# A change to a kernel

A Trainium2 kernel in raw Bass. Each change is traced through the code before it is run; then its result is given, and at the end why.

## The inputs

From the reference program:

~~~python
kernel_name = 'mk_prb_d1_jaxref_r8_8b0793'
~~~

The reference program's inputs, by name, type and shape:

~~~text
L0_attn_x: float32 [8, 512, 128]
L0_attn_Wq_down: float32 [128, 1024]
L0_attn_Wk_down: float32 [128, 1024]
L0_attn_Wv_down: float32 [128, 1024]
L0_attn_Wq_up_c: float32 [64, 4]
L0_attn_Wq_up_e: float32 [64, 4]
L0_attn_Wk_up_c: float32 [64, 4]
L0_attn_Wk_up_e: float32 [64, 4]
L0_attn_Wv_up: float32 [64, 8]
L0_attn_Wc: float32 [128, 128]
L0_ffn_Wqkv: float32 [6, 128, 3072]
L0_ffn_q_scale: float32 [6, 64]
L0_ffn_k_scale: float32 [6, 64]
L0_ffn_Wo: float32 [6, 1024, 128]
L0_ffn_ln_g: float32 [6, 128]
L0_ffn_ln_b: float32 [6, 128]
L0_ffn_W1: float32 [6, 128, 682]
L0_ffn_b1: float32 [6, 682]
L0_ffn_W2: float32 [6, 341, 128]
L0_ffn_b2: float32 [6, 128]
~~~

## The kernel

This version passes the check below. Parts that the changes do not touch are left out, as marked.

~~~python
import math
from contextlib import ExitStack
import numpy as np
import concourse.bass as bass
from concourse import mybir
F32, F32R, BF16 = mybir.dt.float32, mybir.dt.float32r, mybir.dt.bfloat16
ACT = mybir.ActivationFunctionType
ALU = mybir.AluOpType
AX = mybir.AxisListType
P = 128
B, T, C = 8, 512, 128
TT = T // P
NTOK = B * T
HEADS, DA, LAT = 16, 8, 64
DEPTH, D, WIN = 6, 64, 32
HP = HEADS // 2
# ... lines 17 to 19 left out
MASKED = -1.0e30
# ... lines 21 to 23 left out
def shape_constants():
# ... lines 25 to 31 left out
    power = ((t - T // 2) / (WIN // 2)).astype(f32)
# ... lines 33 to 50 left out
    row, key = np.arange(P), np.arange(2 * WIN)
    q = row % WIN
    ok = (key[None] >= q[:, None]) & (key[None] <= q[:, None] + WIN)
    first = ok & (key[None] >= WIN)
    lmask = np.stack([np.tile(np.where(np.concatenate([m, ok], 1), 0.0, MASKED), (1, HP // 2)) for m in (first, ok)], 1)
    tri = np.where(np.arange(P)[None] <= np.arange(P)[:, None], 0.0, MASKED)
    bf = mybir.dt.np(BF16)
    return {
        "c_rot": rot, "c_crot": crot, "c_lmask": lmask.astype(bf), "c_tri": tri.astype(bf),
# ... lines 60 to 66 left out
def build(nc, ins, out, layers=DEPTH):
    ctx = ExitStack()
    with ctx:
# ... lines 70 to 81 left out
        identb = sb("identb", [P], BF16)
        lmask = sb("lmask", [2, HP * 2 * WIN], BF16)
# ... lines 84 to 88 left out
        wo_bd = sb("wo_bd", [HP, 2, C])
        wvo = sb("wvo", [HEADS, C])
# ... lines 91 to 97 left out
        xs = sb("xs", [WIN + T])
        xwin = sb("xwin", [TT, 2, 4, P], F32R)
        p2 = sb("p2", [2, HP, 2, 2 * WIN], F32R)
        ptT = sb("ptT", [2, HP, P], F32R)
        ssq, lnb, rn = sb("ssq", [2, 2, 16]), sb("lnb", [2, 2, 16]), sb("rn", [2, 2, 16])
        smax, ssum, srec = sb("smax", [2, HP]), sb("ssum", [2, HP]), sb("srec", [2, HP])
# ... lines 104 to 113 left out
        ysb = take(2, 8, HEADS * WIN)
        sqb, t12 = take(4, 512), take(2, 2, 512)
        qn = take(4, 512)
        dd, pT = take(2, 512), take(2, 512)
        xw = take(TT, 2, C)
        qbd = take(2, HP, 4, 2, WIN)
        kT = take(HP, WIN + T)
# ... lines 121 to 123 left out
        wqk_raw, wv_raw = take(2 * INNER), take(HP, C)
# ... lines 125 to 130 left out
        assert at[0] <= AREA - 4096 - HP * (WIN + T)
# ... lines 132 to 146 left out
        wd = area[:, NTOK:NTOK + 3 * HP * P].rearrange("p (a b c) -> p a b c", a=3, b=HP)
        xtok = area[:, 0:NTOK].rearrange("p (n c) -> p n c", c=C)
        lx = xn_all.rearrange("p (b t) -> p b t", t=T)
        final = area[:, AREA - 2 * NTOK:AREA].rearrange("p (s b t c) -> p s b t c", s=2, b=B, t=TT)
        lnm, lnv, lnr = sb("lnm", [NTOK // P]), sb("lnv", [NTOK // P]), sb("lnr", [NTOK // P])
        mlp = p2[:, :, :, :, :].rearrange("p a b c d -> p (a b c d)").rearrange("p (s e t) -> p s e t", s=2, e=2)
        mlp_hi, mlp_lo = mlp[:, 0], mlp[:, 1]
        split_qk = mlp
        stacks = xwin[:, :, :, :, :].rearrange("p a b c d -> p (a b c d)").rearrange("p (s g t) -> p s g t", s=2, g=4)
        qm = xwin[:, :, :, :, :].rearrange("p a b c d -> p (a b c d)").rearrange("p (n x t) -> p n x t", n=4, x=2)
        stack_q = wqk_hi[:, :].rearrange("p (g t) -> p g t", g=4)
        stack_k = wqk_lo[:, :].rearrange("p (g t) -> p g t", g=4)
        mrows = ptT[:, :, 0:2, :]
        xs_hi, xs_lo = xwin[:, :, 0, 0, :], xwin[:, :, 1, 0, :]
        chunks = [stacks[:, i // 4, i % 4, :] for i in range(8)]
        chunks += [ptT[:, i // 2, 4 * (i % 2):4 * (i % 2) + 4, :].rearrange("p a b -> p (a b)") for i in range(4)]
        uu_hi = [chunks[0:3], chunks[3:6]]
        uu_lo = [chunks[6:9], chunks[9:12]]
# ... lines 165 to 171 stand in the diff
            "ln0_mean", "ln0_sq", "ln0_rstd", "ln0_x", "xn_tr", "xT_ready", "xs_zero",
            "rows_set", "rows_out0", "rows_out1", "qk_out", "mx_out", "v32_zero", "v32_set", "nmx_zero", "c_proj", "c_half", "c_rope", "c_split",
            "stack_q0", "stack_q1", "stack_q2", "stack_q3", "stack_k0", "stack_k1", "stack_k2", "stack_k3", "qm_ready", "v_mm", "v_half",
            "rows_read", "rows_read_act", "c_s1", "c_mt", "c_mh", "mrow0", "mrow1", "mrow2", "mrow3",
            "c_s2", "c_exp", "c_sel", "c_pv", "c_perm", "c_inv", "c_yraw", "yT_ready", "ca_mm", "res_in", "ca_out",
            "kT_zero", "w_split", "w_split_h", "w_split_a", "rots_ready", "wvo_mm", "wvo_ready", "xs_part", "xs_lower", "xs_high", "xs_ready",
            "proj", "sq", "rotd", "ssq", "ssq_raw", "guard_set", "ln_part", "rn", "add", "qn", "tr", "ev", "score",
            "smax", "sub", "masked", "exp", "ssum", "srec", "pn", "pt", "ptev", "yy", "yev",
            "xwt", "xwev", "oo", "xupd",
            "lx", "lx_zero", "lmean", "ldif", "lsq", "lvar", "lln", "lrs", "xn", "bias", "b1_ready", "mhi", "mlo", "gate", "gelu", "aa",
            "uu", "uh", "ul", "w2_split", "down", "mx",
            "f_in", "f_tr", "f_sum", "f_out",
        )}
        block = ctx.enter_context(nc.Block())
# ... lines 186 to 193 left out
        def behind(t, i, part, lag):
            s = t - lag
            if (part == 0 and s < 0) or (part == 2 and s >= 2 * TT):
                return None
            return s % TT, i + s // TT
# ... lines 199 to 224 left out
        def rows_banks(*op):
            first = 2 * (turn[op] % 2)
            return banks[:, first:first + 2, :]
# ... lines 228 to 231 left out
        def _(sp):
# ... lines 233 to 235 left out
            for dst, name in ((ident, "c_id"), (identb, "c_idb"), (tri, "c_tri"), (krows, "c_rows"), (perm, "c_perm"), (avg, "c_avg")):
                sp.dma_start(dst[:, :], ins[name]).then_inc(S["const"], 16)
            sp.dma_start(lmask[:, :, :], ins["c_lmask"]).then_inc(S["const"], 16)
# ... lines 239 to 318 left out
        def _(pe):
            def mm(o, a, b, start=True, stop=True):
                return nc.tensor.matmul(o, a, b, start=start, stop=stop, skip_group_check=True)
            def split3(o, a_hi, a_lo, b_hi, b_lo):
                mm(o, a_hi, b_hi, True, False)
                mm(o, a_hi, b_lo, False, False)
                return mm(o, a_lo, b_hi, False, True)
            pe.wait_ge(S["const"], 9 * 16)
            for b in range(B):
                if b == 4:
                    pe.wait_ge(S["c_weights"], 8 * 16)
                    for i, (up, n) in enumerate(((upq, 16), (upk, 16), (upv, 8))):
                        for hp in range(HP):
                            m = mm(ps[4 + i][:, hp * 2 * n:(hp + 1) * 2 * n], wd[:, i, hp, :],
# ... lines 333 to 337 left out
                for t in range(TT):
                    m = nc.tensor.transpose(ps[b % 4][:, t * P:(t + 1) * P], xtok[:, b * TT + t, :], ident[:, :])
# ... lines 340 to 347 left out
            def project_causal(a, side):
                o = free_banks("rope", a, side)
                for i in range(2):
                    mm(o[:, i, :], wcomb[:, 2 * side + i, :], xT[:, a * T:(a + 1) * T]).then_inc(S["c_proj"], 1)
            def causal_values(a):
                o = free_banks("v", a)
                for t in range(TT):
                    m = mm(o[:, 0, t * P:(t + 1) * P], xT[:, a * T + t * P:a * T + (t + 1) * P], wcomb[:, 4, :])
# ... lines 356 to 360 left out
            def move_sums(a, j):
                o = free_banks("perm", a, j)
                pe.wait_ge(S["c_yraw"], 2 * a + j + 1)
                mm(o[:, 0, :], perm, yraw).then_inc(S["c_perm"], 1)
            def causal_out(a):
                o = free_banks("out", a)
                pe.wait_ge(S["yT_ready"], 2 * a + 2)
                for t in range(TT):
                    mm(o[:, 0, t * P:(t + 1) * P], yT[:, 0, t * P:(t + 1) * P], wc[:, 0, :], True, False)
                    m = mm(o[:, 0, t * P:(t + 1) * P], yT[:, 1, t * P:(t + 1) * P], wc[:, 1, :], False, True)
                m.then_inc(S["ca_mm"], 1)
            def rows_of_scores(n, u):
# ... lines 373 to 377 left out
                keys, queries = (qt + 1) * P, slice(qt * P, (qt + 1) * P)
                low, high = slice(0, 64), slice(64, P)
                for g, rows in ((0, low), (1, high)):
                    mm(o[:, g, 0:keys], qm[rows, n % 4, x, queries], stack_k[rows, hg, 0:keys], True, False)
                for g, rows in ((0, low), (1, high)):
                    mm(o[:, g, queries], identb[rows, :], tri[rows, :], False, False)
                for g, rows in ((0, low), (1, high)):
                    mm(o[:, g, queries], identb2[rows, :], tri2[rows, :], False, True).then_inc(S["c_s1"], 1)
            def columns_of_scores(n, p):
# ... lines 387 to 390 left out
                o = ps[4 + 2 * p % 3], ps[4 + (2 * p + 1) % 3]
                low, high = slice(0, 64), slice(64, P)
                blocks = (((0, 0),), ((1, 0),), ((2, 0), (3, 2 * P)))[T_]
                for kt, c0 in blocks:
                    for g, rows in ((0, low), (1, high)):
                        m = mm(o[g][:, c0:c0 + T - kt * P], stack_k[rows, hg, kt * P:(kt + 1) * P], qm[rows, n % 4, x, kt * P:T],
                               c0 == 0, True)
                        if kt == blocks[-1][0]:
                            m.then_inc(S["c_s2"], 1)
            def weigh_causal(n):
# ... lines 401 to 405 left out
                for kt in range(TT):
                    pe.wait_ge(S["c_sel"], 4 * n + kt + 1)
                    e, c0 = ((et0, 0), (et1, 0), (et2, 0), (et2, 2 * P))[kt]
                    for r in range(4):
                        m = mm(ps[7][32 * r:32 * r + 32, kt * P:T], v32[:, a % 2, (kt * 4 + r) * 2 + hg // 2, hg % 2, :],
                               e[:, n % 2, r, c0:c0 + T - kt * P], hg % 2 == 0 and kt == 0, hg % 2 == 1 and kt == 3)
# ... lines 412 to 451 left out
            with pe.Fori(0, layers) as l:
                def mean(b):
# ... lines 454 to 456 left out
                    mm(ps[b % 4][:, :], avg[:, :], lx[:, b, :]).then_inc(S["lmean"], 1)
                def variance(b):
# ... lines 459 to 461 left out
                    mm(ps[4 + b % 4][:, :], avg[:, :], lx[:, b, :]).then_inc(S["lvar"], 1)
                pe.wait_ge(S["gelu"], l * (3 * B))
                def step(t, i, part):
                    def g_of(bt):
                        return l * B + bt
                    def join_weights():
# ... lines 468 to 474 left out
                        for j in range(2):
                            hp = 2 * t + j
                            m = mm(mbank[:, j * 256:(j + 1) * 256], wv_raw[:, hp, :],
                                   wo_bd[:, hp, :, :].rearrange("p a b -> p (a b)"))
                        m.then_inc(S["wvo_mm"], 1)
                    def project(c):
                        if not (v := behind(t, i, part, 0)):
                            return
                        tt, bt = v
                        if c == 0:
                            pe.wait_ge(S["xs_ready"], g_of(bt) * 4 + tt + 1)
                        if part == 0 and t == 0:
                            pe.wait_ge(S["w_split"], 8 * l + 2 * c + 2)
                        g = g_of(bt) * 16 + (4 * tt + c)
                        pe.wait_ge(S["sq"], g)
                        pe.wait_ge(S["rotd"], g)
                        w = slice(c * 512, (c + 1) * 512)
                        split3(pj[c % 2][:, :], xs_hi[:, tt, :], xs_lo[:, tt, :], wqk_hi[:, w], wqk_lo[:, w])\
                            .then_inc(S["proj"], 1)
                    def turn_qk(c):
                        if not (v := behind(t, i, part, 1)):
                            return
                        tt, bt = v
                        g = g_of(bt) * 16 + (4 * tt + c)
                        pe.wait_ge(S["qn"], g + 7)
                        if c == 3:
# ... lines 501 to 527 stand in the diff
                            return
                        tt, bt = v
# ... lines 530 to 537 stand in the diff
                        if not (v := behind(t, i, part, lag)):
                            return
                        tt, bt = v
                        m_ = g_of(bt) * 8 + 2 * tt + wp
                        pe.wait_ge(S["ptev"], m_ + 1)
                        pe.wait_ge(S["xwev"], g_of(bt) * 4 + tt + 1)
                        pe.wait_ge(S["yev"], m_)
                        for part_ in range(2):
                            cols = slice(256 * part_, 256 * part_ + 256)
                            for w2_ in range(2):
                                keys = slice(64 * w2_, 64 * w2_ + 64)
                                m = mm(ybank[w2_][:, cols], xw[keys, tt, wp, :], pT[keys, wp, cols])
                                if part_:
                                    m.then_inc(S["yy"], 1)
                    def windows():
                        if not (v := behind(t, i, part, 1)):
                            return
                        tt, bt = v
                        g = g_of(bt) * 4 + tt
                        pe.wait_ge(S["ev"], g * 4 + 3)
                        for wp in range(2):
                            m = nc.tensor.transpose(rbank[:, wp * P:(wp + 1) * P], xs[:, tt * P + wp * WIN:(tt + 1) * P + wp * WIN],
                                                    ident[:, :])
                        m.then_inc(S["xwt"], 1)
                    def project_out(wp):
                        for lag, k in OUT_PARTS[wp]:
                            v = behind(t, i, part, lag)
                            if not v or v[0] % 2 == 0:
                                continue
                            tt, bt = v
                            hf = tt // 2
                            if k == 0:
# ... lines 570 to 576 stand in the diff
                    if part == 2 and t == LAG + 2 * TT - 1:
                        pe.wait_ge(S["rotd"], (l + 1) * (16 * B) + 1)
                        pe.wait_ge(S["sq"], (l + 1) * (16 * B) + 1)
                        pe.wait_ge(S["ev"], (l + 1) * (16 * B))
                        pe.wait_ge(S["masked"], (l + 1) * (8 * B))
                        for b in range(4):
                            mean(b)
# ... lines 584 to 595 stand in the diff
                pipeline(pe, step)
                for b in range(4):
                    if b == 3:
                        pe.wait_ge(S["xupd"], (l + 1) * (2 * B))
                    variance(b)
                    mean(b + 4)
                for b in range(4, B):
                    variance(b)
                pe.wait_ge(S["ldif"], (l + 1) * B)
                pe.wait_ge(S["w1_loaded"], (l + 1) * 16)
                pe.wait_ge(S["w_loaded2"], (l + 1) * (9 * 16))
                for c, (f0, fn) in enumerate(FCH):
                    for j, f in ((c, f0), (3 + c, FF + f0)):
                        m = mm(ps[3][0:fn, j:j + 1], w1[:, f:f + fn], lng[:, 1:2])
                m.then_inc(S["bias"], 1)
                def down(n, e):
                    pe.wait_ge(S["ul"], n * 3 + 3)
                    pe.wait_ge(S["mx"], n - 1 if e else n)
                    for c, (f0, fn) in enumerate(FCH):
                        mm(ps[6 + e][:, :], w2_hi[0:fn, c, :], uu_hi[e][c][0:fn], c == 0, False)
                        mm(ps[6 + e][:, :], w2_hi[0:fn, c, :], uu_lo[e][c][0:fn], False, False)
                        m = mm(ps[6 + e][:, :], w2_lo[0:fn, c, :], uu_hi[e][c][0:fn], False, c == 2)
                    m.then_inc(S["down"], 1)
                def mlp_pair(n0, first):
                    for e in range(2):
                        n = n0 + e
                        pe.wait_ge(S["mlo"], n + 1)
                        for c, (f0, fn) in enumerate(FCH):
                            pe.wait_ge(S["gelu"], (n - 1) * 3 + c + 1 if not first or e else n * 3)
                            f = slice(FF + f0, FF + f0 + fn)
                            split3(ps[c][0:fn, :], w1_hi[:, f], w1_lo[:, f], mlp_hi[:, e, :], mlp_lo[:, e, :])\
                                .then_inc(S["gate"], 1)
                        pe.wait_ge(S["uu"], n * 3)
                        for c, (f0, fn) in enumerate(FCH):
                            if first and e == 0:
# ... lines 631 to 634 left out
                            f = slice(f0, f0 + fn)
                            split3(ps[3 + c][0:fn, :], w1_hi[:, f], w1_lo[:, f], mlp_hi[:, e, :], mlp_lo[:, e, :])\
                                .then_inc(S["aa"], 1)
                        if e and first:
                            pe.wait_ge(S["lln"], (l + 1) * B)
                            pe.wait_ge(S["w2_split"], 2 * l + 2)
                        if e or not first:
# ... lines 642 to 649 left out
            for b in range(B):
                pe.wait_ge(S["mx"], (layers - 1) * B + (b + 1 if b < 6 else B))
                for t in range(TT):
                    c0 = b * T + t * P
                    m = nc.tensor.transpose(ps[b][:, t * P:(t + 1) * P], xT[:, c0:c0 + P], ident[:, :])
                m.then_inc(S["f_tr"], 1)
        @block.scalar
        def _(act):
            def copy(o, i):
                return nc.scalar.activation(o, i, ACT.Copy)
            nc.scalar.preload_act_table_set("natural_log_exp_and_others")
            act.wait_ge(S["eps_set"], 1)
            def turned_tokens(b):
                act.wait_ge(S["xn_tr"], b + 1)
                copy(xT[:, b * T:(b + 1) * T], ps[b % 4][:, :]).then_inc(S["xT_ready"], 1)
            for q in range(4):
# ... lines 666 to 671 left out
                tiles = slice(8 * q, 8 * q + 8)
# ... lines 673 to 682 left out
            for i in range(2):
                act.wait_ge(S["wcomb_mm"], i + 1)
                src = ps[4 + i][:, 0:256].rearrange("p (h s d) -> p h s d", h=HEADS, s=2)
                for s in range(2):
                    copy(wcomb[:, 2 * i + s, :].rearrange("p (h d) -> p h d", h=HEADS), src[:, :, s, :])\
                        .then_inc(S["wcomb_ready"], 1)
            act.wait_ge(S["wcomb_mm"], 3)
            copy(wcomb[:, 4, :].rearrange("p (r g d) -> p g r d", r=4, g=4),
                 ps[6][:, 0:128].rearrange("p (g r d) -> p g r d", g=4, r=4)).then_inc(S["wcomb_ready"], 1)
            for side in range(2):
                copy(split_qk[:, side, 0, :], krows[:, side:side + 1].to_broadcast([P, T])).then_inc(S["rows_set"], 1)
            def exp_pair(n, p):
# ... lines 695 to 699 left out
                for g in range(2):
                    act.wait_ge(S["c_s2"], 12 * n + 2 * p + g + 1)
                    nc.scalar.activation((et0, et1, et2)[T_][:, n % 2, 2 * g + x, :], ps[4 + (2 * p + g) % 3][:, 0:w], ACT.Exp)\
                        .then_inc(S["c_exp"], 1)
            def heads_of_max(n):
# ... lines 705 to 707 left out
                copy(mrows[0:32, n % 2, 0, :], rows_banks("max", n)[0:32, 0, 0:P]).then_inc(S["c_mh"], 1)
            def weighed_causal(a, j):
                act.wait_ge(S["c_pv"], 4 * (4 * a + 2 * j + 2))
                need(act, "yT_ready", 2 * a + j)
                copy(yraw, ps[7][:, :]).then_inc(S["c_yraw"], 1)
# ... lines 713 to 718 left out
            def heads_of_turned(a, side):
# ... lines 720 to 722 left out
                copy(split_qk[:, side, 0, :], ra[:, side, :]).then_inc(S["c_split"], 1)
            def values_out(a):
# ... lines 725 to 728 left out
                copy(v32[:, a % 2, :, 0, 0:DA], cols[:, :, 0, :]).then_inc(S["v_half"], 1)
                act.wait_ge(S["v_half"], a + 1)
                copy(v32[:, a % 2, :, 1, 2 * DA:3 * DA], cols[:, :, 1, :]).then_inc(S["rows_read_act"], 1)
# ... lines 732 to 753 left out
            def heads_of_weights(l):
                act.wait_ge(S["w_loaded"], (l + 1) * (5 * 16))
                for c in range(4):
                    w = slice(c * 512, (c + 1) * 512)
                    copy(wqk_hi[:, w], wqk_raw[:, w]).then_inc(S["w_split_h"], 1)
# ... lines 759 to 761 left out
            with act.Fori(0, layers) as l:
                def heads_of_tokens(tt, bt):
                    g = (l * B + bt) * 4 + tt
                    act.wait_ge(S["xs_part"], g + 1)
                    c0 = WIN + tt * P
                    copy(xs_hi[:, tt, :], xs[:, c0:c0 + P]).then_inc(S["xs_high"], 1)
# ... lines 768 to 771 left out
                def step(t, i, part):
                    def g_of(bt):
                        return l * B + bt
                    def joined_weights():
# ... lines 776 to 778 left out
                        copy(wvo[:, 4 * t:4 * t + 4, :], mbank[:, :].rearrange("p (a b) -> p a b", a=4))\
                            .then_inc(S["wvo_ready"], 1)
                    def square(c):
                        if not (v := behind(t, i, part, 0)):
                            return
                        tt, bt = v
                        g = g_of(bt) * 16 + (4 * tt + c)
                        act.wait_ge(S["proj"], g + 1)
                        act.wait_ge(S["ssq_raw"], g + 1 - c % 2)
                        nc.scalar.activation(sqb[:, c, :], pj[c % 2][:, :], ACT.Square).then_inc(S["sq"], 1)
                    def norms(lag, half):
                        if not (v := behind(t, i, part, lag)):
                            return
                        tt, bt = v
                        n = (g_of(bt) * 4 + tt) * 2 + half
# ... lines 794 to 800 left out
                        act.wait_ge(S["qn"], (g_of(bt) * 16 + 4 * tt + 2 * half))
                        nc.scalar.activation(rn[:, tt % 2, half, :], lnb[:, tt % 2, half, :], ACT.Exp, scale=-0.5)\
                            .then_inc(S["rn"], 1)
                    def turned_qk(c):
                        if not (v := behind(t, i, part, 1)):
                            return
                        tt, bt = v
                        act.wait_ge(S["tr"], g_of(bt) * 16 + (4 * tt + c) + 4)
                        if part == 0 and t == 1:
                            act.wait_ge(S["kT_zero"], 1)
                        if c == 0:
                            act.wait_ge(S["score"], (g_of(bt) * 4 + tt) * 2)
                        src = rbank[:, :].rearrange("p (j w q) -> p j w q", j=4, w=4)
                        if c < 2:
                            for h2 in range(2):
                                r = slice(64 * h2, 64 * h2 + 64)
                                m = copy(qbd[r, tt % 2, 4 * c:4 * c + 4, :, h2, :], src[r])
                        else:
                            m = copy(kT[:, 4 * (c - 2):4 * (c - 2) + 4, WIN + tt * P:WIN + (tt + 1) * P],
                                     rbank[:, :].rearrange("p (j q) -> p j q", j=4))
                        m.then_inc(S["ev"], 1)
                    def exp(lag, wp):
                        if not (v := behind(t, i, part, lag)):
                            return
                        tt, bt = v
                        act.wait_ge(S["sub"], g_of(bt) * 8 + 2 * tt + wp + 1)
                        nc.scalar.activation(dd[:, wp, :], dd[:, wp, :], ACT.Exp).then_inc(S["exp"], 1)
                    def mask_ahead(lag, wp):
                        if not (v := behind(t, i, part, lag)):
                            return
# ... lines 831 to 837 stand in the diff
                        tt, bt = v
# ... lines 839 to 845 stand in the diff
                        tt, bt = v
                        m_ = g_of(bt) * 8 + 2 * tt + wp
                        act.wait_ge(S["yy"], m_ * 2 + 4)
                        act.wait_ge(S["oo"], g_of(bt) * 2 + tt // 2)
                        pairs_of_windows = ysb[:, tt // 2, 4 * (tt % 2):4 * (tt % 2) + 4, :].rearrange("p (a b) n -> p b a n", b=2)
                        copy(pairs_of_windows[:, wp, :, :], banks[:, 5:7, :]).then_inc(S["yev"], 1)
                    def windows():
                        if not (v := behind(t, i, part, 1)):
                            return
                        tt, bt = v
                        g = g_of(bt) * 4 + tt
                        act.wait_ge(S["xwt"], g + 1)
                        if not (part == 0 and t - 1 < TT):
                            act.wait_ge(S["yy"], g * 4 - 10)
                        copy(xw[:, tt, :, :], rbank[:, 0:256].rearrange("p (w c) -> p w c", w=2)).then_inc(S["xwev"], 1)
                    for wp in range(2):
# ... lines 862 to 873 stand in the diff
                        turned_qk(2 * wp + 1)
                    joined_weights()
                    if part == 2 and t == LAG + 2 * TT - 1:
                        for b in range(4):
                            square_tokens(b)
                heads_of_tokens(0, 0)
                heads_of_tokens(1, 0)
                pipeline(act, step)
                def inverse_deviation(b):
                    act.wait_ge(S["lvar"], l * B + b + 1)
                    nc.scalar.activation(lrs[:, b, :], ps[4 + b % 4][:, :], ACT.Ln, bias=eps[:, :]).then_inc(S["lln"], 1)
                    act.wait_ge(S["lln"], l * B + b + 1)
                    nc.scalar.activation(lrs[:, b, :], lrs[:, b, :], ACT.Exp, scale=-0.5).then_inc(S["lrs"], 1)
                for b in range(4):
                    inverse_deviation(b)
                    square_tokens(b + 4)
                    if b == 1:
                        act.wait_ge(S["w1_loaded"], (l + 1) * 16)
                        act.wait_ge(S["mx"], l * B)
                        copy(w1_hi[:, :], w1).then_inc(S["w_split_a"], 1)
# ... lines 894 to 897 left out
                for c, (f0, fn) in enumerate(FCH):
                    m = copy(w2_hi[0:fn, c, :], w2[0:fn, c, :])
# ... lines 900 to 902 left out
                def heads_of_values(n, e, first=False):
                    for c, (f0, fn) in enumerate(FCH):
                        act.wait_ge(S["uu"], n * 3 + c + 1)
                        if c == 0 and not first:
                            act.wait_ge(S["down"], n - 1)
                        copy(uu_hi[e][c][0:fn], uu[0:fn, e, c, :]).then_inc(S["uh"], 1)
                def gates(n, e):
                    for c, (f0, fn) in enumerate(FCH):
# ... lines 911 to 913 left out
                        nc.scalar.activation(gg[0:fn, e, c, :], ps[c][0:fn, :], ACT.Gelu,
                                             bias=b1[0:fn, 3 + c:4 + c]).then_inc(S["gelu"], 1)
                for e in range(2):
                    if e:
                        heads_of_values(l * B, 0, first=True)
                    act.wait_ge(S["xn"], l * B + 3 * e + 3)
                    for c, (f0, fn) in enumerate(FCH):
                        act.wait_ge(S["gate"], (l * B + e) * 3 + c + 1)
                        nc.scalar.activation(gg[0:fn, e, c, :], ps[c][0:fn, :], ACT.Gelu,
# ... lines 923 to 931 left out
        def _(dve):
            tt_, ts_ = nc.vector.tensor_tensor, nc.vector.tensor_scalar
            def bc(v, shape, axis):
                return v.unsqueeze(axis).to_broadcast(shape)
# ... lines 936 to 939 left out
            for name, n in (("sq", 1), ("rotd", 1), ("ssq_raw", 3), ("add", 1), ("tr", 3), ("score", 2), ("yy", 2),
# ... lines 941 to 950 left out
            for q in range(4):
                tiles = slice(8 * q, 8 * q + 8)
                dve.wait_ge(S[f"xload{q}"], 16)
                nc.vector.tensor_reduce(lnm[:, tiles], xtok[:, tiles, :], AX.X, ALU.add).then_inc(S["ln0_mean"], 1)
# ... lines 955 to 964 left out
            def rope(a, side):
# ... lines 966 to 968 left out
                tt_(ra[:, side, :], o[:, 0, :], crot[:, 2 * side, :], ALU.mult).then_inc(S["c_half"], 1)
                dve.wait_ge(S["c_proj"], a * 4 + 2 * side + 2)
                dve.wait_ge(S["c_half"], a * 2 + side + 1)
                tt_(rb_[:, side, :], o[:, 1, :], crot[:, 2 * side + 1, :], ALU.mult).then_inc(S["rows_read"], 1)
            def maxima(n, u):
# ... lines 974 to 977 left out
                nc.vector.tensor_reduce(nmx[:, n % 2, 0:16].rearrange("p (g x t) -> p g x t", g=2, t=TT)[:, :, x, qt],
                                        rows_banks("unit", n, u)[:, :, 0:(qt + 1) * P], AX.X, ALU.max, negate=True)\
                    .then_inc(S["rows_read"], 1)
            def rests_of_max(n):
                dve.wait_ge(S["c_mh"], n + 1)
                tt_(mrows[0:32, n % 2, 1, :], rows_banks("max", n)[0:32, 0, 0:P], mrows[0:32, n % 2, 0, :].bitcast(F32), ALU.subtract)\
                    .then_inc(S["rows_read"], 1)
            def causal_sum(a):
                dve.wait_ge(S["ca_mm"], a + 1)
                dve.wait_ge(S["res_in"], (a + 1) * 16)
                tt_(xres[:, 1, :, :], rows_banks("out", a)[:, 0, :].rearrange("p (t c) -> p t c", t=TT), xres[:, 0, :, :], ALU.add)\
# ... lines 989 to 1011 left out
            nc.vector.memset(xs[:, 0:WIN + 1], 0.0).then_inc(S["xs_zero"], 1)
            def prepare_weights(l):
                dve.wait_ge(S["w_loaded"], (l + 1) * (5 * 16))
                for c in range(4):
                    w = slice(c * 512, (c + 1) * 512)
                    dve.wait_ge(S["w_split_h"], 4 * l + c + 1)
                    tt_(wqk_lo[:, w], wqk_raw[:, w], wqk_hi[:, w].bitcast(F32), ALU.subtract).then_inc(S["w_split"], 2)
                for s in range(2):
                    for u in range(2):
                        m = tt_(rots[:, :, s, u, :], rot[:, :, s, u, :], bc(qks[:, s, u, :], [P, TT, D], 1), ALU.mult)
# ... lines 1022 to 1024 left out
            with dve.Fori(0, layers) as l:
                def deviation(b):
                    dve.wait_ge(S["lmean"], l * B + b + 1)
                    dve.wait_ge(S["lx"], l * B + b + 1)
                    tt_(ld[:, b, :], lx[:, b, :], ps[b % 4][:, :], ALU.subtract).then_inc(S["ldif"], 1)
# ... lines 1030 to 1032 left out
                def step(t, i, part):
                    def g_of(bt):
                        return l * B + bt
                    def rotate(c):
                        if not (v := behind(t, i, part, 0)):
                            return
                        tt, bt = v
                        g = g_of(bt) * 16 + (4 * tt + c)
# ... lines 1041 to 1043 left out
                        src = bc(pj[c % 2][:, :].rearrange("p (h d) -> p h d", h=8), [P, 2, 8, D], 1)
                        tt_(t12[:, c % 2, :, :].rearrange("p u (h d) -> p u h d", h=8), src,
                            bc(rots[:, tt, s, :, :], [P, 2, 8, D], 2), ALU.mult).then_inc(S["rotd"], 1)
                    def square_sums(half):
                        if not (v := behind(t, i, part, 0)):
                            return
                        tt, bt = v
                        g = g_of(bt) * 16 + (4 * tt + 2 * half)
                        dve.wait_ge(S["sq"], g + 3)
                        dve.wait_ge(S["ln_part"], g_of(bt) * 8 + 2 * tt + half)
                        nc.vector.tensor_reduce(ssq[:, tt % 2, half, :], sqb[:, 2 * half:2 * half + 2, :].rearrange("p c (h d) -> p (c h) d", h=8), AX.X, ALU.add)\
                            .then_inc(S["ssq_raw"], 2)
                    def shift(wp):
                        if not (v := behind(t, i, part, 2)):
                            return
# ... lines 1059 to 1070 stand in the diff
                        tt, bt = v
                        m_ = g_of(bt) * 8 + 2 * tt + wp
                        dve.wait_ge(S["exp"], m_ + 1)
                        d3 = dd[:, wp, :].rearrange("p (h k) -> p h k", h=HP)
                        nc.vector.tensor_reduce(ssum[:, wp, :], d3, AX.X, ALU.add).then_inc(S["ssum"], 1)
                        dve.wait_ge(S["ssum"], m_ + 1)
                        nc.vector.reciprocal(srec[:, wp, :], ssum[:, wp, :]).then_inc(S["srec"], 1)
                    def shift_early():
                        if part == 2 and t == LAG + 2 * TT - 2:
                            dve.wait_ge(S["oo"], (l + 1) * (2 * B))
                            dve.wait_ge(S["xupd"], (l + 1) * (2 * B) - 2)
                            nc.vector.memset(lx[64:128, :, 0:1], 0.0).then_inc(S["lx_zero"], 1)
                            dve.wait_ge(S["lx_zero"], l + 1)
                            for b in range(B - 1):
                                shift_tokens(b)
                    def update():
                        v = behind(t, i, part, LAG)
# ... lines 1088 to 1090 left out
                        hf = tt // 2
                        dve.wait_ge(S["oo"], g_of(bt) * 2 + hf + 2)
                        dst = xT[:, bass.ds(bt * T + hf * 256, 256)]
                        tt_(dst, mbank[:, 0:256], dst, ALU.add).then_inc(S["xupd"], 1)
                    if part == 2 and t == LAG + 2 * TT - 1:
                        dve.wait_ge(S["pt"], (l + 1) * (8 * B) + 2)
                        dve.wait_ge(S["tr"], (l + 1) * (16 * B) + 3)
                        dve.wait_ge(S["xwev"], (l + 1) * (4 * B))
# ... lines 1099 to 1115 left out
                def first_split(e):
# ... lines 1117 to 1120 left out
                    tt_(mlp_lo[:, e, :], src, mlp_hi[:, e, :].bitcast(F32), ALU.subtract).then_inc(S["mlo"], 1)
# ... lines 1122 to 1125 left out
                for b in range(B):
                    if b + 5 < B:
                        deviation(b + 5)
                    if b == 2:
                        dve.wait_ge(S["w_split_a"], 2 * l + 1)
                        tt_(w1_lo[:, :], w1, w1_hi[:, :].bitcast(F32), ALU.subtract).then_inc(S["w_split_a"], 1)
# ... lines 1132 to 1135 left out
                    if b == 5:
                        dve.wait_ge(S["bias"], l + 1)
                        added = ps[3][:, 0:6].rearrange("p (s c) -> p s c", s=2)
                        biases = b1[:, :].rearrange("p (s c) -> p s c", s=2)
                        last = FCH[2][1]
                        tt_(biases[:, :, 0:2], added[:, :, 0:2], biases[:, :, 0:2], ALU.add).then_inc(S["b1_ready"], 1)
                        tt_(biases[0:last, :, 2], added[0:last, :, 2], biases[0:last, :, 2], ALU.add).then_inc(S["b1_ready"], 1)
                dve.wait_ge(S["w2_split"], 2 * l + 1)
                for c, (f0, fn) in enumerate(FCH):
                    m = tt_(w2_lo[0:fn, c, :], w2[0:fn, c, :], w2_hi[0:fn, c, :].bitcast(F32), ALU.subtract)
                m.then_inc(S["w2_split"], 1)
                def split_tokens(n, first, e):
                    dve.wait_ge(S["aa"], (n - 1) * 3)
                    src = xn_all[:, bass.ds(first * T, T)]
                    nc.vector.tensor_copy(mlp_hi[:, e, :], src).then_inc(S["mhi"], 1)
                    dve.wait_ge(S["mhi"], n + 1)
                    tt_(mlp_lo[:, e, :], src, mlp_hi[:, e, :].bitcast(F32), ALU.subtract).then_inc(S["mlo"], 1)
                def gated(n, e, c):
# ... lines 1154 to 1156 left out
                    nc.vector.scalar_tensor_tensor(uu[0:fn, e, c, :], ps[3 + c][0:fn, :], b1[0:fn, c:c + 1],
                                                   gg[0:fn, e, c, :], ALU.add, ALU.mult).then_inc(S["uu"], 1)
                def add_result(n, batch, e):
                    dve.wait_ge(S["down"], n + 1)
                    dst = xT[:, bass.ds(batch * T, T)]
                    nc.vector.scalar_tensor_tensor(dst, ps[6 + e][:, :], lng[:, 2:3], dst, ALU.add, ALU.add)\
# ... lines 1163 to 1180 left out
            for b in range(B):
                dve.wait_ge(S["f_tr"], b + 1)
                tt_(final[:, 1, b, :, :], ps[b][:, :].rearrange("p (t c) -> p t c", t=TT), final[:, 0, b, :, :], ALU.add)\
                    .then_inc(S["f_sum"], 1)
        @block.gpsimd
        def _(pool):
# ... lines 1187 to 1198 left out
            def causal_part(n, kt):
                pool.wait_ge(S["c_exp"], 12 * n + (4, 8, 12, 12)[kt])
                e, c0 = ((et0, 0), (et1, 0), (et2, 0), (et2, 2 * P))[kt]
                diagonal = e[:, n % 2, :, c0:c0 + P]
# ... lines 1203 to 1208 left out
            def rests_of_turned(a, side):
                pool.wait_ge(S["c_split"], 4 * a + 2 * side + 1)
                nc.gpsimd.tensor_tensor(split_qk[:, side, 1, :], ra[:, side, :], split_qk[:, side, 0, :].bitcast(F32), ALU.subtract)\
# ... lines 1212 to 1240 left out
            nc.gpsimd.memset(qbd.rearrange("p a b c d e -> p (a b c d e)"), 0.0)
            nc.gpsimd.memset(kT[:, :, 0:WIN], 0.0).then_inc(S["kT_zero"], 1)
            pool.wait_ge(S["xs_zero"], 1)
            with pool.Fori(0, layers) as l:
                def load_tile(tt, bt, again):
# ... lines 1246 to 1249 left out
                    c0, base = WIN + tt * P, bt * T + tt * P
                    late = 1 if tt == 0 else 0
                    lower, upper = xs[0:64, c0:c0 + P], xs[64:128, c0 + late:c0 + P]
                    x_lower, x_upper = xT[0:64, bass.ds(base, P)], xT[64:128, bass.ds(base - 1 + late, P - late)]
                    pt_(lower, x_lower, xs[0:64, 0:1].to_broadcast([64, P]), ALU.subtract).then_inc(S["xs_lower"], 1)
                    pool.wait_ge(S["xs_lower"], g + 1)
                    pt_(upper, x_upper, xs[64:128, 0:1].to_broadcast([64, P - late]), ALU.subtract).then_inc(S["xs_part"], 1)
                    pool.wait_ge(S["xs_part"], g + 1)
                def rests_of_tile(tt, bt):
                    g = (l * B + bt) * 4 + tt
                    c0 = WIN + tt * P
                    pool.wait_ge(S["xs_high"], g + 1)
                    pt_(xs_lo[:, tt, :], xs[:, c0:c0 + P], xs_hi[:, tt, :].bitcast(F32), ALU.subtract)\
                        .then_inc(S["xs_ready"], 1)
                def step(t, i, part):
                    def g_of(bt):
                        return l * B + bt
                    def load_next():
                        if v := behind(t, i, part, -2):
                            tt, bt = v
                            pool.wait_ge(S["add"], (g_of(bt) * 4 + tt) * 4 - 4)
                            load_tile(*v, not (part == 0 and t + 2 < TT))
                    def add(c):
                        if not (v := behind(t, i, part, 0)):
                            return
                        tt, bt = v
                        g = g_of(bt) * 16 + (4 * tt + c)
# ... lines 1277 to 1282 left out
                    def scale(lag, c):
                        if not (v := behind(t, i, part, lag)):
                            return
                        tt, bt = v
                        g = g_of(bt) * 16 + (4 * tt + c)
                        half = c // 2
                        pool.wait_ge(S["rn"], g_of(bt) * 8 + (2 * tt + half + 1))
# ... lines 1290 to 1293 left out
                    def normalise(lag, wp):
                        if not (v := behind(t, i, part, lag)):
                            return
                        tt, bt = v
                        m_ = g_of(bt) * 8 + 2 * tt + wp
                        pool.wait_ge(S["srec"], m_ + 1)
                        pt_(dd[:, wp, :].rearrange("p (h k) -> p h k", h=HP),
                            dd[:, wp, :].rearrange("p (h k) -> p h k", h=HP),
                            srec[:, wp, :].unsqueeze(2).to_broadcast([P, HP, 64]), ALU.mult).then_inc(S["pn"], 1)
                    for wp in range(2):
# ... lines 1304 to 1310 left out
                        if wp == 0 and not (part == 0 and t == 0) and (v := behind(t, i, part, -1)):
# ... lines 1312 to 1320 left out
                with pool.Fori(0, B // 2) as j:
                    for e in range(2):
                        n = l * B + 2 * j + e
                        for c, (f0, fn) in enumerate(FCH):
                            pool.wait_ge(S["uh"], n * 3 + c + 1)
                            pt_(uu_lo[e][c][0:fn], uu[0:fn, e, c, :], uu_hi[e][c][0:fn].bitcast(F32), ALU.subtract)\
                                .then_inc(S["ul"], 1)
def kernel(L0_attn_x, L0_attn_Wq_down, L0_attn_Wk_down, L0_attn_Wv_down, L0_attn_Wq_up_c, L0_attn_Wq_up_e,
# ... lines 1329 to 1333 left out
    def turned(w):
        return np.asarray(w).T.reshape(HP, P, C).transpose(1, 0, 2)
# ... lines 1336 to 1344 left out
    Wo = np.asarray(L0_ffn_Wo).reshape(DEPTH, HP, 2, D, C).transpose(0, 2, 3, 1, 4)
    WvT = W[:, :, 2 * INNER:].transpose(0, 2, 1).reshape(DEPTH, HP, P, C).transpose(0, 2, 1, 3)
# ... lines 1347 to 1368 left out
~~~

## The check

Each version is built for the chip and then run in the instruction-level simulator with its race detector on. The run must end, and the outputs must be finite and agree with the reference within bounds. A version can fail by a data race, a semaphore race, a deadlock, NaN or inf, wrong values, a read of memory that it has not written, or a refusal by the build. The simulator fills memory that was never written with NaN and refuses most reads of bytes that still belong to an earlier tile.

## Change 1, to the kernel above

~~~diff
--- before.py
+++ after.py
@@ -165,7 +165,8 @@
         spare = sb("spare", [28])
         banks = ctx.enter_context(nc.psum_tensor("bank", [P, 8, 512], F32))
         ps = [banks[:, i, :] for i in range(8)]
-        pj, rbank, sbank, tbank, ybank, mbank = ps[0:2], ps[2], ps[3], ps[4], ps[5:7], ps[7]
+        pj, rbank, ybank, mbank = ps[0:2], ps[2], ps[5:7], ps[7]
+        sbanks = banks[:, 3:5, 0:256]
         S = {n: sem(n) for n in (
             "const", "xload0", "xload1", "xload2", "xload3", "c_weights", "eps_set", "wo_zero", "w_loaded", "w_loaded2", "w1_loaded", "w2_loaded",
             "wcomb_mm", "wcomb_ready",
@@ -501,27 +502,37 @@
                             pe.wait_ge(S["xwev"], g_of(bt) * 4 + tt + 1)
                         else:
                             pe.wait_ge(S["ev"], g)
+                        if c % 2 == 1 and (w := behind(t, i, part, 3)):
+                            pe.wait_ge(S["ptev"], g_of(w[1]) * 8 + 2 * w[0] + c // 2 + 1)
                         for j in range(4):
                             m = nc.tensor.transpose(rbank[:, j * P:(j + 1) * P], qn[:, c, j * P:(j + 1) * P],
                                                     ident[:, :])
                         m.then_inc(S["tr"], 1)
-                    def score(wp):
+                    def masked_and_turned(wp):
                         if not (v := behind(t, i, part, 2)):
                             return
                         tt, bt = v
                         pe.wait_ge(S["ev"], g_of(bt) * 16 + 4 * tt + 4)
                         if part == 0 and t == 2 and wp == 0:
                             pe.wait_ge(S["sub"], g_of(bt) * 8)
-                            mm(sbank[:, :], identb[:, :], lmask[:, 0, :], True, False)
+                            pe.wait_ge(S["ptev"], g_of(bt) * 8)
+                            for h2 in range(2):
+                                mm(sbanks[:, h2, :], identb[:, :], lmask[:, 0, 256 * h2:256 * h2 + 256], True, False)
                         else:
                             pe.wait_ge(S["masked"], g_of(bt) * 8 + 2 * tt + wp)
-                        for g in range(HP):
-                            for x in range(2):
-                                hp, w = 2 * (g // 2) + x, wp + 2 * (g % 2)
-                                k0 = tt * P + w * WIN
-                                m = mm(sbank[64 * x:64 * x + 64, g * 64:(g + 1) * 64],
-                                       qbd[:, tt % 2, hp, w, :, :].rearrange("p a b -> p (a b)"),
-                                       kT[:, hp, k0:k0 + 2 * WIN], False, x == 1 and g == HP - 1)
+                    def score(wp):
+                        if not (v := behind(t, i, part, 2)):
+                            return
+                        tt, bt = v
+                        for i_ in range(2):
+                            for w in range(2):
+                                k0, c0 = tt * P + (wp + 2 * w) * WIN, (2 * i_ + w) * 64
+                                for j in range(4):
+                                    for h2 in range(2):
+                                        rows, hp = slice(64 * h2, 64 * h2 + 64), 4 * i_ + j
+                                        m = mm(sbanks[WIN * j:WIN * j + WIN, h2, c0:c0 + 64],
+                                               qbd[rows, tt % 2, hp, wp + 2 * w, h2, :], kT[rows, hp, k0:k0 + 2 * WIN],
+                                               False, i_ == 1 and w == 1)
                         m.then_inc(S["score"], 1)
                     def turn_p(wp):
                         if not (v := behind(t, i, part, 3)):
@@ -530,8 +541,15 @@
                         m_ = g_of(bt) * 8 + 2 * tt + wp
                         pe.wait_ge(S["pn"], m_ + 2)
                         pe.wait_ge(S["ptev"], m_)
+                        if v := behind(t, i, part, 1):
+                            if wp == 0:
+                                pe.wait_ge(S["ev"], g_of(v[1]) * 16 + 4 * v[0] + 1)
+                            else:
+                                pe.wait_ge(S["xwev"], g_of(v[1]) * 4 + v[0] + 1)
+                        else:
+                            pe.wait_ge(S["ev"], (l + 1) * (16 * B))
                         for j in range(4):
-                            m = nc.tensor.transpose(tbank[:, j * P:(j + 1) * P], dd[:, wp, j * P:(j + 1) * P],
+                            m = nc.tensor.transpose(rbank[:, j * P:(j + 1) * P], dd[:, wp, j * P:(j + 1) * P],
                                                     ident[:, :])
                         m.then_inc(S["pt"], 1)
                     def weigh(lag, wp):
@@ -570,7 +588,7 @@
                                 pe.wait_ge(S["yev"], g_of(bt) * 8 + 2 * tt + 2)
                                 pe.wait_ge(S["xupd"], g_of(bt) * 2 + hf)
                             for h in range(4 * k, 4 * k + 4):
-                                m = mm(mbank[:, 0:256], wvo[:, h, :], ysb[:, hf, :, h * WIN:(h + 1) * WIN],
+                                m = mm(mbank[:, 0:256], wvo[:, 2 * (h % HP) + h // HP, :], ysb[:, hf, :, h * WIN:(h + 1) * WIN],
                                        h == 0, h == HEADS - 1)
                             if k == 3:
                                 m.then_inc(S["oo"], 1)
@@ -584,12 +602,17 @@
                     for wp in range(2):
                         turn_qk(2 * wp)
                         project(2 * wp)
-                        project(2 * wp + 1)
                         if wp == 1:
                             windows()
+                        weighing = behind(t, i, part, 4 - wp)
+                        if not weighing:
+                            masked_and_turned(wp)
+                        project(2 * wp + 1)
+                        turn_p(wp)
+                        if weighing:
+                            masked_and_turned(wp)
+                        weigh(4 - wp, 1 - wp)
                         score(wp)
-                        turn_p(wp)
-                        weigh(4 - wp, 1 - wp)
                         turn_qk(2 * wp + 1)
                         project_out(wp)
                     join_weights()
@@ -831,7 +854,7 @@
                         tt, bt = v
                         act.wait_ge(S["sub"], g_of(bt) * 8 + 2 * tt + wp + 1)
                         first = tt == TT - 1 and wp == 1
-                        copy(sbank[:, :], lmask[:, 0 if first else 1, :]).then_inc(S["masked"], 1)
+                        copy(sbanks, lmask[:, 0 if first else 1, :].rearrange("p (b n) -> p b n", b=2)).then_inc(S["masked"], 1)
                     def turned_p(wp):
                         if not (v := behind(t, i, part, 3)):
                             return
@@ -839,7 +862,7 @@
                         m_ = g_of(bt) * 8 + 2 * tt + wp
                         act.wait_ge(S["pt"], m_ + 3)
                         act.wait_ge(S["yy"], m_ * 2)
-                        copy(pT[:, wp, :], tbank[:, :]).then_inc(S["ptev"], 1)
+                        copy(pT[:, wp, :], rbank[:, :]).then_inc(S["ptev"], 1)
                     def weighed(lag, wp):
                         if not (v := behind(t, i, part, lag)):
                             return
@@ -862,12 +885,12 @@
                         mask_ahead(3 - wp, 1 - wp)
                         turned_qk(2 * wp)
                         square(2 * wp)
+                        if wp == 1:
+                            windows()
                         square(2 * wp + 1)
                         exp(3 - wp, 1 - wp)
+                        turned_p(wp)
                         norms(1 - wp, 1 - wp)
-                        if wp == 1:
-                            windows()
-                        turned_p(wp)
                         weighed(4 - wp, 1 - wp)
                         if wp == 0 and not (part == 0 and t == 0) and (v := behind(t, i, part, -1)):
                             heads_of_tokens(*v)
@@ -1059,12 +1082,12 @@
                         tt, bt = v
                         m_ = g_of(bt) * 8 + 2 * tt + wp
                         dve.wait_ge(S["score"], m_ + 3)
-                        s3 = sbank[:, :].rearrange("p (h k) -> p h k", h=HP)
-                        nc.vector.tensor_reduce(smax[:, wp, :], s3, AX.X, ALU.max).then_inc(S["smax"], 1)
+                        s3 = sbanks.rearrange("p b (h k) -> p b h k", h=4)
+                        nc.vector.tensor_reduce(smax[:, wp, :].rearrange("p (b h) -> p b h", b=2), s3, AX.X, ALU.max).then_inc(S["smax"], 1)
                         dve.wait_ge(S["smax"], m_ + 1)
                         dve.wait_ge(S["pt"], m_ + 1)
-                        tt_(dd[:, wp, :].rearrange("p (h k) -> p h k", h=HP), s3,
-                            bc(smax[:, wp, :], [P, HP, 64], 2), ALU.subtract).then_inc(S["sub"], 1)
+                        tt_(dd[:, wp, :].rearrange("p (b h k) -> p b h k", b=2, h=4), s3,
+                            bc(smax[:, wp, :].rearrange("p (b h) -> p b h", b=2), [P, 2, 4, 64], 3), ALU.subtract).then_inc(S["sub"], 1)
                     def sums(lag, wp):
                         if not (v := behind(t, i, part, lag)):
                             return
~~~

### Trace

1. Hunks in order.
- Banks: `tbank` (bank 4) and `sbank` (bank 3) go; `sbanks = banks[:, 3:5, 0:256]` covers half of each.
- PE `turn_qk`: odd c adds a wait on `ptev`.
- PE `score` is split: `masked_and_turned` holds the waits and the first mask matmuls, and `score` becomes 32-row outputs from 64-row operands.
- PE `turn_p`: writes `rbank` (bank 2), with new waits on `ev` or `xwev`.
- `project_out`: `wvo` index `2 * (h % HP) + h // HP`.
- PE step order: `turn_p` and `weigh` now precede `score`.
- ACT: the mask copy goes to `sbanks`, `turned_p` reads `rbank`, and `windows` and `turned_p` move earlier.
- DVE `shift`: 4-D views of `sbanks`.

2. Head order. Score writes row 32j+q, bank h2, column (2i+w)*64+k, for hp = 4i+j. `dd` is then (h2, i, w, k), so each 128-column chunk is 2*h2+i with rows (w, k) after the transpose and columns (j, q). The column order in `pT` and `ysb` is therefore h' = 8*h2 + hp. `wvo` is filled as 4t+2j+a = 2*hp+h2. The new index 2*(h'%8)+h'//8 gives 2*hp+h2, which matches. The row halves w pair with `xw[keys, tt, wp, :]`, whose rows 64w.. start at window wp+2w, and the score reads `k0 = tt*P + (wp+2*w)*WIN`. The values line up.

3. Mask. `lmask` depends on row % 32 and alternates [m, ok] every 64 columns, four times over 512. Either half of 256 is [m, ok, m, ok], matching w = 0, 1, 0, 1. The ACT copy views it as (b n) with b=2, which fits `sbanks`.

4. Accumulation bits. In each layer the first trip (part 0, t=2, wp=0) runs the mask matmul with start=True on columns 0..255 of both banks over all quadrants. That sets the bits, and the later start=False scores add. ACT writes leave bits alone, as the Trainium skill says of PSUM, so copied masks are added to. Does anything clear bank 3 or 4 within the pipeline? Transposes now go to bank 2, and the means into bank 3 come after `masked` reaches (l+1)*8B. The bits hold.

5. Row tiles. K=64 at partitions 0 or 64, M=32 at 32j. Half h2=0 writes bank 3 only and h2=1 bank 4 only, so two row tiles never share a bank; `rows_of_scores` uses the same split. One increment hangs on the last matmul, where `weigh` puts one on each row tile. Could h2=0's last output be unfinished? The TensorE page has matmuls complete in program order and calls a single increment on the last tile sound. That answers it.

6. Bank 2 sharing. PE write order per step is qk0, p0, qk1, qk2, windows, p1, qk3.
- p0 waits `ev` at 16g+4tt+1, which is qk0 copied out.
- qk1 waits `ptev` at 8g+2tt+1 for the lag-3 tile: c//2 = 0, so p0 is copied.
- qk2 waits `ev >= g`, so qk1 is copied; windows waits `ev` at 4g+3, which is qk2.
- p1 waits `xwev` +1. qk3 waits `xwev` and `ptev` at 2tt+2.
- The next qk0 waits `ev >= g`.
In the tail, where lag 1 is gone, p0 waits `ev >= (l+1)*(16*B)` and p1 waits `ptev >= m_`, so p0 is copied. In the prologue's first three steps lag 3 is absent and no p exists.
Rebinding `v` in `turn_p` comes after `m_` is set, and tt and bt are not used afterwards.

7. End of layer. `mean(2)` writes bank 2 at t = LAG+2*TT-1, guarded by `ev` and `masked`, not `ptev`. Is the last `turned_p(1)` read ordered? It belongs to step 3+2*TT-1. `weigh(4, 1)` at step 4+2*TT-1 waits `ptev >= m_+1` on PE. The mean block stands ahead of the wp loop, so the order holds if LAG is at least 5. LAG's value and `OUT_PARTS` are not printed. `project_out` can start only after `weigh(4, 1)`, and its four quarters are spread over wp slots by (lag, k) pairs, with `update` at LAG after the last. This suggests 5 or more but is not proved.

8. Bank 4 at layer edges. The first mask matmul waits `sub` and `ptev` at 8g. Bank 4 was read earlier by `gated` in the MLP; `down` waits `ul`, which follows `uu`, so PE is past it. In layer 0, `weigh_causal` waits `c_sel`, after `c_exp`. At the end, `variance(0)` into bank 4 follows the `masked` wait, which follows the last `sub`.

9. Deadlock, wp=0. ACT: `mask_ahead(3, 1)` needs the previous step's score; then qk0, squares 0 and 1, exp(3,1), turned_p(0), norms(1,1), weighed(4,1), turned_qk(1). PE: qk0, project 0 and 1, p0, mask wait, weigh(4,1), score(0), qk1. p0 needs `pn` for lag 3, wp 0, whose `exp(2, 0)` ran in the previous step. Each ACT wait on PE is met by an earlier PE entry.

10. wp=1. ACT: `mask_ahead(2, 0)` needs score(0), already issued; then qk2, square 2, windows, square 3, exp(2,0), turned_p(1). PE: qk2, project 2, windows, project 3, p1, weigh(3,0), score(1), qk3. p1 needs `xwev`, and the ACT copy precedes `turned_p`. Its `pn` needs exp(3,1), from wp=0. Pool's and DVE's step order is left out. Could `turn_p` before `score` close a cycle there? `shift(wp)` already waits `pt >= m_+1`, the same step's p, so those engines already had to serve p before finishing that shift. ACT `windows` waits `yy >= 4g-10`, which is tile g-4 weighed one step earlier.

11. Operands and counts. `sbanks` as (b h k) is three free dims, as `rotate` already uses; there is one PSUM input. The reduce gives [2, 4] into `smax`. The `score`, `pt`, `masked` and `ptev` counts per unit are unchanged. With `weighing` true or false, `masked_and_turned` runs once per wp, always before `score`.

12. Weighing. No fault is established. The riskiest new access is bank 2 shared by probability transposes and q/k transposes, closed by the odd-c `ptev` wait and the `ev`/`xwev` waits in `turn_p`. Left open are the end-of-layer `mean(2)` with LAG unseen, and single-increment row tiling if the detector is stricter than program order. A pass is expected, with a data race the likeliest alternative.

Verdict before the run: it passes the check (chance of passing: 74 in 100).

### Result

The version passed the check. It also gave the right result on a Trainium2 chip.

## Why change 1 passed

A near version failed with a data race:

~~~text
PsumBankConflict: PSUM bank conflict (core 0): Activation READ(bank) and the earlier PE WRITE(bank) both use PSUM bank 2, partitions 0-31, and nothing orders them: the earlier instruction is PE instruction #6446 and engine Activation is only synchronized with PE instructions through #6438.
Prior Instruction I-6610 :  PE Matmult out=[dt.float32@bank_set+1408:[[4096, 128], [1, 128]]] in=[dt.float32@sb_ident_set:[[128, 128], [1, 128]], dt.float32@sb_area_set+14720:[[25856, 128], [1, 128]]] start_tensor_calc=True stop_tensor_calc=True is_transpose=True tile_size=(128, 128) tile_position=(0, 0)  update:S[s_pt]++1
[cut]
~~~

From that version to this one:

~~~diff
--- before.py
+++ after.py
@@ -547,4 +547,6 @@
                             else:
                                 pe.wait_ge(S["xwev"], g_of(v[1]) * 4 + v[0] + 1)
+                        else:
+                            pe.wait_ge(S["ev"], (l + 1) * (16 * B))
                         for j in range(4):
                             m = nc.tensor.transpose(rbank[:, j * P:(j + 1) * P], dd[:, wp, j * P:(j + 1) * P],
~~~

The new sharing of `rbank` is the weak point. Bank 2 now holds the q/k transposes, the windows and the probability transposes that used to have `tbank`, so every PE write must follow ACT's copy of the previous contents.

In a full step, `turn_p` waits on `ev` or `xwev` from the lag-1 tile. In the drain of part 2, `behind(t, i, part, 1)` gives None and both waits vanish. `masked_and_turned` does wait for `ev` at `16 * g + 4 * tt + 4`, but with `weighing` true it is now called after `turn_p`. Only the `else` with `pe.wait_ge(S["ev"], (l + 1) * (16 * B))` keeps p0 behind the layer's last `turned_qk(3)`.

The near version lacks that `else`. Its message names a PE transpose with `s_pt`, at bank offset 1408 = 2*512 + 3*128, so the j = 3 transpose of `turn_p`. It conflicts with an ACT read of bank 2, ordered with PE only through #6438. The read is not named; likely it is the last `turned_qk(3)`.

The rule is in the message and the PSUM page: two engines on one bank and quadrant need ordering. In the kernel before the change, p went to `tbank`, bank 4, so this pair did not meet.

The trace in hindsight. The forecast was right. Step 6 decided it: it followed bank 2 into the tail, where lag 1 is gone, and named `ev >= (l+1)*(16*B)` as p0's wait. It did not remark that the reorder puts `masked_and_turned`'s own `ev` wait too late to help. Step 7 rested on the unprinted LAG and `OUT_PARTS`, and step 10 on left-out Pool and DVE order. The pass settles, for the simulator, that `mean(2)` raced with nothing and that no cycle formed. The single increment after eight row and column tiles (step 5) also passed the detector. The chip run gave the right result; that alone does not prove each ordering there.

To carry over. When two pipeline stages are made to share a PSUM bank, check the drain trips where the neighbouring stage is absent and its conditional waits disappear. Check too whether a reorder has moved a covering wait behind the write.
